# A change to a kernel

A Trainium2 kernel in raw Bass for eight cores. Each change is traced through the code before it is run; then its result is given, and at the end why.

## The inputs

From the reference program:

~~~python
kernel_name = 'mk_prb_d1_jaxref_4096_8fb84b'
def setup_inputs(seed: int = 0):
    np.random.seed(seed)
    _w = jnp.asarray
    def _L0_attn_setup():
        import jax, jax.numpy as jnp
        import numpy as np
        EMB = 4096
        HEADS = 32
        SCALE = 4
        D = EMB // HEADS
        HKV = HEADS // SCALE
        B, S = (2, 2048)
        key = jax.random.key(seed)
        ks = jax.random.split(key, 7)
        std = 0.02
        return {'x': jax.random.normal(ks[0], (B, S, EMB), jnp.float32), 'Wq': jax.random.normal(ks[1], (EMB, D, HEADS), jnp.float32) * std, 'bq': jnp.zeros((D, HEADS), jnp.float32), 'Wk': jax.random.normal(ks[2], (EMB, D, HKV), jnp.float32) * std, 'bk': jnp.zeros((D, HKV), jnp.float32), 'Wv': jax.random.normal(ks[3], (EMB, D, HKV), jnp.float32) * std, 'bv': jnp.zeros((D, HKV), jnp.float32)}
    _L0_attn_in = _L0_attn_setup()
    def _L0_ffn_setup():
        import jax, jax.numpy as jnp
        import numpy as np
        SCALING = 32.0 / 16.0
        def _dequantize(qweight, scales, zeros):
            high = (qweight >> 4).astype(jnp.float32)
            low = (qweight & 15).astype(jnp.float32)
            O, half = qweight.shape
            w = jnp.stack([high, low], axis=-1).reshape(O, half * 2)
            return w * scales.astype(jnp.float32)[:, None] + zeros.astype(jnp.float32)[:, None]
        key = jax.random.key(seed)
        ks = jax.random.split(key, 6)
        B, S, IN, OUT, R = (4, 2048, 4096, 4096, 16)
        x = jax.random.normal(ks[0], (B, S, IN), dtype=jnp.float32)
        qweight = jax.random.randint(ks[1], (OUT, IN // 2), 0, 256, dtype=jnp.int32)
        scales = (jax.random.uniform(ks[2], (OUT,), dtype=jnp.float32) * 0.01 + 0.0001).astype(jnp.float16)
        zeros = (jax.random.normal(ks[3], (OUT,), dtype=jnp.float32) * 0.05).astype(jnp.float16)
        lora_A = jax.random.normal(ks[4], (R, IN), dtype=jnp.float32) * (1.0 / np.sqrt(IN))
        lora_B = jax.random.normal(ks[5], (OUT, R), dtype=jnp.float32) * 0.01
        return {'x': x, 'qweight': qweight, 'scales': scales, 'zeros': zeros, 'lora_A': lora_A, 'lora_B': lora_B}
    _L0_ffn_in = _L0_ffn_setup()
    _d = {
        "L0_attn_x": _L0_attn_in["x"],
        "L0_attn_Wq": _L0_attn_in["Wq"],
        "L0_attn_bq": _L0_attn_in["bq"],
        "L0_attn_Wk": _L0_attn_in["Wk"],
        "L0_attn_bk": _L0_attn_in["bk"],
        "L0_attn_Wv": _L0_attn_in["Wv"],
        "L0_attn_bv": _L0_attn_in["bv"],
        "L0_ffn_qweight": _L0_ffn_in["qweight"],
        "L0_ffn_scales": _L0_ffn_in["scales"],
        "L0_ffn_zeros": _L0_ffn_in["zeros"],
        "L0_ffn_lora_A": _L0_ffn_in["lora_A"],
        "L0_ffn_lora_B": _L0_ffn_in["lora_B"],
    }
    _x0 = _d["L0_attn_x"]
    _d["L0_attn_x"] = jax.random.normal(jax.random.fold_in(jax.random.key(seed), 1), (1, 16384, 4096), dtype=_x0.dtype)
    del _x0
    return _d
~~~

## The kernel

This version passes the check below. Parts that the changes do not touch are left out, as marked.

~~~python
import numpy as np
import ml_dtypes
from contextlib import ExitStack
import concourse.bass as bass
import concourse.mybir as mybir
import concourse.bass_utils as _bu
from concourse.bass_utils import run_bass_kernel_spmd
if not getattr(_bu, "_ldw_patched", False):
    _orig_run_command = _bu.run_command
    def _run_command_ldw(cmd, *a, **kw):
        try:
            cmd = ["--enable-ldw-opt=true" if c == "--enable-ldw-opt=false" else c
# ... lines 13 to 21 left out
FP8 = mybir.dt.float8e4
I32 = mybir.dt.int32
U8 = mybir.dt.uint8
# ... lines 25 to 29 left out
TOKC = 2048
MT = TOKC // 128
KT = 32
# ... lines 33 to 38 left out
XS = 512.0
DENSE = (NU - MT) * KT
# ... lines 41 to 46 left out
def hit(s, off, period, n):
    q, r = divmod(s - off, period)
# ... lines 49 to 116 left out
LAST_AT = {OUT_AT[MT - 1, i // 2] + 3 + 5 * (i % 2): u for i, u in enumerate(LAST)}
# ... lines 118 to 140 left out
def build_program():
    nc = bass.Bass("TRN2", target_bir_lowering=False)
    xin = nc.dram_tensor("xin", [TOKC, 4096], F32, kind="ExternalInput").ap()
    wq = nc.dram_tensor("wq", [8192, 2048], F32, kind="ExternalInput").ap()
    wk = nc.dram_tensor("wk", [256, 16384], F32, kind="ExternalInput").ap()
    wv = nc.dram_tensor("wv", [256, 16384], F32, kind="ExternalInput").ap()
    qt = nc.dram_tensor("qt", [8192, 1024], I32, kind="ExternalInput").ap()
    aaug = nc.dram_tensor("aaug", [128, 544], F32, kind="ExternalInput").ap()
# ... lines 149 to 160 left out
    wqs_d = nc.dram_tensor("wqs_d", [256, 16384], BF16, kind="Internal").ap()
# ... lines 162 to 164 left out
    bd = nc.dram_tensor("bd", [1, 2048], BF16, kind="Internal").ap()
    od = nc.dram_tensor("od", [TOKC, 1152], F32, kind="Internal").ap()
    ogd = nc.dram_tensor("ogd", [TOKC, 1024], BF16, kind="Internal").ap()
    with ExitStack() as ctx:
        psum = lambda *a: ctx.enter_context(nc.psum_tensor(*a))
        XB = 16512
        TB = XB + 131072
        def sb(name, shape, dtype, off):
# ... lines 173 to 180 stand in the diff
        l1p = sb("l1p", [128, 128], F32, TB + 79872)
        sums = sb("sums", [128, 17], F32, TB + 81248)
        abf = sb("abf", [128, KT, 17], BF16, TB + 16384)
        tl = sb("tl", [128, 2, 512], F32, TB + 18432)
        xrl = sb("xrl", [128, 4, 512], F32, TB + 24576)
        xt0 = sb("xt0", [128, 4096], F32, TB + 32768)
        xt1 = sb("xt1", [128, 4096], F32, TB + 49152)
        xns = sb("xns", [128, 4096], BF16, TB + 65536)
        scl = sb("scl", [128, 512], F16, TB + 73728)
        bzl = sb("bzl", [128, 512], BF16, TB + 74752)
# ... lines 191 to 198 stand in the diff
        kbd = sb("kbd", [128, 4, 128], BF16, TB + 8704)
        qbd = sb("qbd", [128, 4, 128], BF16, TB + 9728)
        sel = sb("sel", [128, 4, 128], BF16, TB + 10752)
        et = sb("et", [128, 2048], BF16, TB + 11776)
# ... lines 203 to 205 left out
        ffw = sb("ffw", [128, 3, 4, 2048], U8, TB + 24576)
        raw = sb("raw", [128, 2, 1024], U8, TB + 49152)
# ... lines 208 to 211 left out
        fy = [sb(f"fy{i}", [128, 512], F32, TB + off) for i, off in
              enumerate((71680, 73728, 51200, 53248))]
        fz = [sb(f"fz{i}", [128, 512], F32, TB + off) for i, off in
              enumerate((0, 2048, 4096, 6144, 11776, 13824, 15872))]
# ... lines 216 to 222 left out
        stats = sb("stats", [128, 8, 6], F32, TB + 80992)
# ... lines 224 to 226 left out
        ogl = sb("ogl", [128, 2, 128], BF16, TB + 81248)
        pd = [psum("pd0", [128, 512], F32), psum("pd1", [128, 512], F32),
              psum("pd2", [128, 512], F32)]
        pa = psum("pa", [128, 512], F32)
# ... lines 231 to 237 stand in the diff
            return sems[-1]
        s_cst = sem("cst")
        s_br = sem("br")
# ... lines 241 to 247 stand in the diff
        s_yl = [sem(f"yl{i}") for i in range(4)]
        s_st = sem("st")
        s_sq = sem("sq")
        s_eps = sem("eps")
        s_rs = sem("rs")
        s_xn = sem("xn")
        s_tp = sem("tp")
        s_tv = sem("tv")
        s_ta = sem("ta")
        s_wl = [sem(f"wl{i}") for i in range(6)]
        s_wr = sem("wr")
# ... lines 259 to 265 stand in the diff
        s_wst = [sem("wst0"), sem("wst1")]
        s_abf = sem("abf")
        s_ones = sem("ones")
        s_lz = sem("lz")
        s_l1 = sem("l1")
        s_lp = sem("lp")
        s_ls = sem("ls")
        s_l1e = sem("l1e")
        s_rl = [sem(f"rl{i}") for i in range(8)]
        s_raw = [sem("raw0"), sem("raw1")]
        s_dq = sem("dq")
# ... lines 277 to 279 left out
        s_main = sem("main")
        s_t1 = sem("t1")
        s_l2 = sem("l2")
        s_t2 = sem("t2")
        s_xr = [sem("xr0"), sem("xr1"), sem("xr2")]
        s_add = sem("add")
# ... lines 286 to 311 left out
        for i, s_ in enumerate(sems):
            [nc.sync, nc.scalar, nc.vector, nc.tensor, nc.gpsimd][i % 5].sem_clear(s_)
        nc.all_engine_barrier()
        def oct_free(e, o):
            blk_i, part = divmod(o, 4)
            if part < 3:
                e.wait_ge(s_wr, 3 * blk_i + part + 1)
# ... lines 319 to 326 stand in the diff
            if u < MT:
                e.wait_ge(s_yl[u % 4], 16 * (u // 4 + 1))
            else:
                e.wait_ge(s_y[u % 3], 16 * nth(u, 3))
# ... lines 331 to 333 left out
        def sp_prog(e):
# ... lines 335 to 348 left out
                    wq_load(i + 2)
                if i % 2 == 1:
                    wq_store(i // 2)
            def y_store(u):
# ... lines 353 to 376 stand in the diff
            e.wait_ge(s_wl[3], 16)
# ... lines 378 to 383 stand in the diff
            e.wait_ge(s_wst[1], 16 * 16)
# ... lines 385 to 392 stand in the diff
                    e.wait_ge(s_B, 8 * (b - 1))
                for dst, src in ((kst, kd), (qst, qd)):
                    rows = src[b * 64:(b + 1) * 64, :].rearrange(
                        "(s t) (g d) -> (t g) s d", s=4, g=8)
# ... lines 397 to 405 left out
            def x_load(u):
# ... lines 407 to 409 left out
                e.dma_start(out=xr[:, u % 3, :],
                            in_=xin[m * 128:(m + 1) * 128, nb * 512:(nb + 1) * 512]
# ... lines 412 to 415 left out
            for s in range(-LEAD, DENSE + TAIL):
# ... lines 417 to 419 left out
                if nb is not None and nb >= 2:
                    if nb >= 3:
                        e.wait_ge(s_t1, 16 * (nb - 1))
                    e.dma_start(out=sc[:, nb % 2, :],
                                in_=scin[:, nb * 512:(nb + 1) * 512].to_broadcast([128, 512])
# ... lines 425 to 472 left out
        def pe_prog(e):
            def turn(m):
                for q in range(4):
                    e.wait_ge(s_xn, 2 * m + 1 + q // 2)
                    if m >= 1:
                        e.wait_ge(s_tv if q < 2 else s_ta, 2 * (m - 1) + q % 2 + 1)
                    for t in range(8):
                        k = 8 * q + t
                        ins = e.transpose(pt[q][:, t * 128:(t + 1) * 128],
                                          xns[:, k * 128:(k + 1) * 128], ident)
                    ins.then_inc(s_tp, 1)
            def bank0(u):
                b = (u + 2) % 3
                return ps[:, b * 512:(b + 1) * 512]
            def bank_free(n):
                if n < 3:
                    e.wait_ge(s_t2, MT - 2 + n)
                elif n == 3:
                    e.wait_ge(s_l1e, MT)
                else:
                    p = n - 4
                    if p < 32:
                        e.wait_ge(s_kq, p + 1)
                    elif p < 64:
                        e.wait_ge(s_ve, p - 31)
                    else:
                        e.wait_ge(s_kq, p - 31)
# ... lines 500 to 502 left out
            def low_rank_0(u):
                e.wait_ge(s_t1, u + 1)
                e.wait_ge(s_l1e, u + 1)
                if u == 0:
# ... lines 507 to 551 stand in the diff
                        oo = 4 * blk_i + o
                        if mg == 0:
                            oct_ready(oo)
                        for mm in range(4):
                            m = 4 * mg + mm
                            n = 16 * blk_i + m
                            if o == 0:
                                bank_free(n)
                            for kk in range(8):
                                k = 8 * o + kk
                                ins = e.matmul(ps[:, mm * 512:(mm + 1) * 512],
                                               xnT[:, k, m * 128:(m + 1) * 128],
                                               ring[:, (oo + 4) % 6 * 8 + kk, :],
                                               start=(k == 0), stop=(k == KT - 1))
                            if o == 3:
                                ins.then_inc(s_dm, 1)
                            if n == 1 and o == 0:
                                low_rank_0(MT - 1)
                        if mg == 3 and o < 3:
                            ins.then_inc(s_wr, 1)
            def dense_heads(blk_i):
                for tg in range(4):
                    for o in range(4):
                        oo = 4 * blk_i + o
                        if tg == 0:
                            oct_ready(oo)
                        for ct in range(4):
                            if o == 0:
                                bank_free(16 * blk_i + 4 * tg + ct)
                            for kk in range(8):
                                k = 8 * o + kk
                                ins = e.matmul(ps[:, ct * 512:(ct + 1) * 512],
                                               ring[:, (oo + 4) % 6 * 8 + kk,
                                                    ct * 128:(ct + 1) * 128],
                                               xnT[:, k, tg * 512:(tg + 1) * 512],
                                               start=(k == 0), stop=(k == KT - 1))
                            if o == 3:
                                ins.then_inc(s_dm, 1)
                        if tg == 3 and o < 3:
                            ins.then_inc(s_wr, 1)
# ... lines 592 to 597 left out
            def dense(s):
# ... lines 599 to 606 left out
                if c == 0 and q == 0:
                    if u >= MT + 3:
                        e.wait_ge(s_t2, u - 2)
                    else:
                        e.wait_ge(s_tv, 2 * MT)
                        e.wait_ge(s_ta, 2 * MT)
                if m == 0 and q == 0:
                    e.wait_ge(s_dq, 8 * nb + c + 1)
                k = 2 * c + q % 2 + 16 * (q // 2)
                hb = 2 * nb - 1 + c // 4
                ins = e.matmul(pd[u % 3][:, :], xnT[:, k, m * 128:(m + 1) * 128],
                               ffw[:, hb % 3, c % 4, q * 512:(q + 1) * 512].bitcast(FP8),
                               start=(c == 0 and q == 0), stop=(c == 7 and q == 3),
                               skip_group_check=True)
                if c == 7 and q == 3:
                    ins.then_inc(s_main, 1)
                elif m == 15 and q == 3 and c < 4:
                    ins.then_inc(s_fr, 1)
            def low_rank(u):
# ... lines 626 to 629 left out
                e.matmul(pd[u % 3][:, :], l1b[0:17, m * 128:(m + 1) * 128], bz[:, nb % 2, :],
                         start=True, stop=True, skip_group_check=True).then_inc(s_l2, 1)
            def scores(H):
# ... lines 633 to 636 left out
                else:
                    e.wait_ge(s_kq, 64)
                for j in (2 * hh, 2 * hh + 1):
                    ins = e.matmul(ps[:, j * 512:(j + 1) * 512],
                                   qst[32 * j:32 * j + 32, (g // 4) % 2, g % 4, :],
                                   kbd[32 * j:32 * j + 32].rearrange("p i e -> p (i e)"),
                                   start=True, stop=True, skip_group_check=True)
                ins.then_inc(s_A, 1)
            def turn_max(H):
                hh = H % 2
                e.wait_ge(s_mx, H + 1)
                e.matmul(ps[:, hh * 1024:hh * 1024 + 128], mx[:, hh, :], ident,
                         start=True, stop=True, skip_group_check=True).then_inc(s_mt, 1)
            def scores_t(H):
# ... lines 651 to 653 left out
                for j in (2 * hh, 2 * hh + 1):
                    e.matmul(ps[:, j * 512:(j + 1) * 512],
                             kst[32 * j:32 * j + 32, (g // 4) % 2, g % 4, :],
                             qbd[32 * j:32 * j + 32].rearrange("p i e -> p (i e)"),
                             start=True, stop=False, skip_group_check=True)
                if H == 0:
                    e.wait_ge(s_sel, 16)
                for i in range(4):
                    for j in (2 * hh, 2 * hh + 1):
                        ins = e.matmul(ps[:, j * 512 + i * 128:j * 512 + (i + 1) * 128],
                                       sel[32 * j:32 * j + 32, i, :], mts[32 * j:32 * j + 32, :],
                                       start=False, stop=True, skip_group_check=True)
                ins.then_inc(s_B, 1)
            def values(H):
                g, hh = divmod(H, 2)
                m = g // 8
                e.wait_ge(s_ex, H + 1)
                if H % 16 == 0:
                    e.wait_ge(s_v[m % 2], 32 * (m // 2 + 1))
                if hh == 0:
                    if g == 0:
                        e.wait_ge(s_zero, 2)
                        e.wait_ge(s_ones, 1)
                    else:
                        e.wait_ge(s_ev, g)
                for j in (2 * hh, 2 * hh + 1):
                    for i in range(4):
                        t = 4 * j + i
                        ins = e.matmul(pa[32 * i:32 * i + 9, j * 128:(j + 1) * 128],
                                       vt[:, m % 2, :, (g % 8) * 16 + t],
                                       et[:, t * 128:(t + 1) * 128],
                                       start=True, stop=True, skip_group_check=True)
                ins.then_inc(s_av, 1)
# ... lines 687 to 693 stand in the diff
                    if 1 <= k <= NH:
                        scores_t(k - 1)
                H = hit(s, S0 + AT_MT, HP, NH)
                if H is not None:
# ... lines 698 to 702 left out
        def dve_prog(e):
            def tile_stats(m, parts=None):
                if m >= 1:
                    e.wait_ge(s_st, 3 * m)
                for j in range(8):
# ... lines 708 to 715 stand in the diff
                e.wait_ge(s_st, 3 * m + 2)
                if m >= 1:
                    e.wait_ge(s_xn, 2 * m)
                e.wait_ge(s_sq, m + 1)
                e.reciprocal(rstd[:, 0:1], std).then_inc(s_st, 1)
                e.wait_ge(s_st, 3 * m + 3)
                e.tensor_scalar(rstd[:, 1:2], mv[:, 0:1], rstd[:, 0:1], -1.0, ALU.mult,
                                ALU.mult).then_inc(s_rs, 1)
            def tile_evict(m):
                for q in range(2):
                    e.wait_ge(s_tp, 4 * m + q + 1)
                    e.tensor_copy(xnT[:, 8 * q:8 * q + 8, m * 128:(m + 1) * 128],
                                  pt[q].rearrange("p (k t) -> p k t", k=8)).then_inc(s_tv, 1)
# ... lines 729 to 739 stand in the diff
                e.tensor_tensor(wraw[:, i % 2, 0:1024], wraw[:, i % 2, 0:1024],
                                wraw[:, i % 2, 1024:2048], ALU.add).then_inc(s_ws1, 1)
            def wq_sum2(i):
                q = i // 2
                e.wait_ge(s_ws1, i + 1)
                if i % 2 == 0 and q >= 2:
                    e.wait_ge(s_wst[q % 2], 16 * (q // 2))
                e.tensor_tensor(wsum[:, q % 2, i % 2, :], wraw[:, i % 2, 0:512],
# ... lines 748 to 754 stand in the diff
                                ALU.bitwise_and).then_inc(s_dq, 1)
            def split(n, half):
                nb, c = divmod(n, 8)
                hb = 2 * nb - 1 + c // 4
                src = raw[:, n % 2, :]
                if half == 1:
                    e.tensor_scalar(ffw[:, hb % 3, c % 4, 1024:2048], src, 15, None,
                                    ALU.bitwise_and).then_inc(s_dq, 1)
# ... lines 763 to 766 left out
                elif c < 4:
                    if nb >= 3:
                        e.wait_ge(s_main, 16 * (nb - 1))
# ... lines 770 to 773 left out
                e.tensor_scalar(ffw[:, hb % 3, c % 4, 0:1024], src, 4, None,
                                ALU.logical_shift_right)
            def parts_evict(m):
                e.wait_ge(s_l1, m + 1)
                if m >= 1:
                    e.wait_ge(s_ls, m)
                e.tensor_copy(l1p, ps[:, 1536:1664]).then_inc(s_lp, 1)
            def lora_evict(m):
                if m == 0:
                    e.wait_ge(s_cst, 80)
                    e.wait_ge(s_lz, 3)
                e.wait_ge(s_ls, m + 1)
                e.tensor_scalar(l1b[0:17, m * 128:(m + 1) * 128], ps[0:17, 1664:1792], lsc[:, 0:1],
                                None, ALU.mult).then_inc(s_l1e, 1)
            def scale_0(u):
                e.wait_ge(s_main, u + 1)
                if u == 0:
                    e.wait_ge(s_scl, 16)
                if u >= 2:
                    e.wait_ge(s_add, u - 1)
                b = (u + 2) % 3
                e.tensor_tensor(tl[:, u % 2, :], ps[:, b * 512:(b + 1) * 512], scl,
                                ALU.mult).then_inc(s_t1, 1)
            def add_low_0(u):
                e.wait_ge(s_l2, u + 1)
                e.wait_ge(s_t1, u + 1)
# ... lines 800 to 837 stand in the diff
            e.wait_ge(s_zero, 2)
            i = 0
            for mg in range(8):
                for _ in range(3 if mg else 0):
# ... lines 842 to 863 left out
            def row_max(H):
# ... lines 865 to 867 left out
                e.reduce_max(dst, ps[:, hh * 1024:(hh + 1) * 1024].rearrange(
                    "p (j i e) -> p j i e", j=2, i=4), axis=AX.X).then_inc(s_mx, 1)
            def max_rows(H):
# ... lines 871 to 875 left out
                mt = ps[p0:p0 + 64, hh * 1024:hh * 1024 + 128]
                e.tensor_copy(mts[p0:p0 + 64, :], mt).then_inc(s_r, 1)
            def scale(u):
                nb, m = divmod(u, MT)
                e.wait_ge(s_main, u + 1)
# ... lines 881 to 884 left out
                e.tensor_tensor(tt[:, u % 2, :], pd[u % 3][:, :], sc[:, nb % 2, :],
                                ALU.mult).then_inc(s_t1, 1)
            def add_low(u):
                e.wait_ge(s_l2, u + 1)
                e.wait_ge(s_t1, u + 1)
                e.tensor_tensor(tt[:, u % 2, :], pd[u % 3][:, :], tt[:, u % 2, :],
                                ALU.add).then_inc(s_t2, 1)
# ... lines 892 to 894 left out
            def attn_out(m, i):
# ... lines 896 to 903 left out
                e.tensor_tensor(og.rearrange("p (d h) -> p d h", h=8)[:, d, :],
                                ods[:, 0:8, d].rearrange("p h d -> p d h"),
                                ods[:, 8, d].unsqueeze(2).broadcast_to([128, 32, 8]),
                                ALU.mult).then_inc(s_og, 1)
            for s in range(DENSE + TAIL):
                H = hit(s, S0 + 1, HP, NH)
                if H is not None:
                    row_max(H)
                H = hit(s, S0 + AT_MT + 1, HP, NH)
# ... lines 913 to 925 left out
        def act_prog(e):
# ... lines 927 to 930 left out
            e.dma_start(out=sums, in_=sumin).then_inc(s_cst, 16)
            e.dma_start(out=bks, in_=bkin.rearrange("o (p c) -> p (o c)", p=128)
                        ).then_inc(s_br, 16)
            e.dma_start(out=bqs, in_=bqin.rearrange("o (j p c) -> p (o j) c", j=4, p=128)
                        ).then_inc(s_br, 16)
# ... lines 936 to 942 stand in the diff
                e.wait_ge(s_st, 3 * m + 2)
                e.activation(std, mv[:, 1:2], AF.Sqrt, bias=epsc,
                             scale=1.0 / (XS * XS)).then_inc(s_sq, 1)
                e.wait_ge(s_rs, m + 1)
# ... lines 947 to 953 stand in the diff
                    e.wait_ge(s_tp, 4 * m + q + 1)
                    e.activation(xnT[:, 8 * q:8 * q + 8, m * 128:(m + 1) * 128],
                                 pt[q].rearrange("p (k t) -> p k t", k=8),
                                 AF.Identity).then_inc(s_ta, 1)
            def kq_store(n):
                blk_i, r = divmod(n, 16)
# ... lines 960 to 966 stand in the diff
            for n in range(32, 64):
                vb, r = divmod(n - 32, 16)
                tg, ct = divmod(r, 4)
# ... lines 970 to 980 stand in the diff
                hh = H % 2
                e.wait_ge(s_B, H + 1)
                if H >= 2:
                    e.wait_ge(s_av, H - 1)
                e.activation(et[:, hh * 1024:(hh + 1) * 1024],
                             ps[:, hh * 1024:(hh + 1) * 1024], AF.Exp,
                             scale=INVSQ / (XS * XS)).then_inc(s_ex, 1)
# ... lines 988 to 999 left out
            for s in range(DENSE + TAIL):
                H = hit(s, S0 + HP + 1, HP, NH)
# ... lines 1002 to 1009 left out
            for i, u in enumerate(LAST):
                stored(e, u)
                e.dma_start(out=fz[i], in_=out_rows(u)).then_inc(s_zl[i], 16)
            for i, u in enumerate(LAST):
                e.wait_ge(s_zx, i + 1)
                e.dma_start(out=out_rows(u), in_=fz[i]).then_inc(s_zs, 16)
            e.wait_ge(s_zs, 16 * len(LAST))
        def pool_prog(e):
            e.memset(epsc, EPS / (XS * XS)).then_inc(s_eps, 1)
# ... lines 1019 to 1025 stand in the diff
                if o < 16:
                    src, nb = (wk, blk_i) if blk_i < 2 else (wv, blk_i - 2)
                else:
                    src, nb = wqs_d, blk_i - 4
                    for i in range(2):
                        e.wait_ge(s_wst[i], 16 * (8 * nb + 2 * part + 2))
                e.dma_start(out=ring[:, a * 8:(a + 1) * 8, :].rearrange("p k n -> p (k n)"),
                            in_=src[nb * 128:(nb + 1) * 128, part * 4096:(part + 1) * 4096]
                            ).then_inc(s_wl[o % 6], 16)
# ... lines 1035 to 1063 stand in the diff
                    e.wait_ge(s_xn, 2 * (MT - 1))
                    e.wait_ge(s_cp, MT - 1)
                    octet(0)
                    octet(1)
                if m == MT:
# ... lines 1069 to 1076 stand in the diff
            octet(4)
            for i in range(4):
                e.wait_ge(s_yl[i], 64)
            octet(5)
            for o in range(6, 24):
# ... lines 1082 to 1085 left out
            def raw_load(n):
                if n >= 2:
                    e.wait_ge(s_dq, n - 1)
                e.dma_start(out=raw[:, n % 2, :],
                            in_=qt[n * 128:(n + 1) * 128, :]).then_inc(s_raw[n % 2], 16)
# ... lines 1091 to 1105 left out
            def diagonal(g, dst, src, prior, prior_n):
# ... lines 1107 to 1110 left out
                e.tensor_tensor(dst, src[:, b % 2, g % 4, :].unsqueeze(1).broadcast_to([128, 4, 128]),
                                mask[:, 0:4].unsqueeze(2).broadcast_to([128, 4, 128]),
                                ALU.mult).then_inc(s_kb, 1)
            def add_x(u):
                nb, m = divmod(u, MT)
                e.wait_ge(s_xr[u % 3], 16 * nth(u, 3))
                if direct(u):
# ... lines 1118 to 1125 left out
                    e.tensor_tensor(y, y, a.unsqueeze(2).broadcast_to([128, 128, 4]),
                                    ALU.add).then_inc(s_add, 1)
                    e.wait_ge(s_add, ADDS[u] - 1)
                e.wait_ge(s_t2, u + 1)
                e.tensor_tensor(xr[:, u % 3, :], xr[:, u % 3, :], tt[:, u % 2, :],
                                ALU.add).then_inc(s_add, 1)
            def add_og(u):
# ... lines 1133 to 1137 left out
                e.tensor_tensor(y, y, og[:, nb * 128:(nb + 1) * 128].unsqueeze(2).broadcast_to(
                    [128, 128, 4]), ALU.add).then_inc(s_fx, 1)
            def add_last(u):
# ... lines 1141 to 1145 left out
                e.tensor_tensor(y, y, og[:, nb * 128:(nb + 1) * 128].unsqueeze(2).broadcast_to(
                    [128, 128, 4]), ALU.add).then_inc(s_zx, 1)
# ... lines 1148 to 1172 left out
def _host_layouts(Wq, bq, Wk, bk, Wv, bv, qweight, lora_A, lora_B):
# ... lines 1174 to 1191 left out
    return dict(wq=np.ascontiguousarray(wq_t), wk=np.ascontiguousarray(wk_t),
                wv=np.ascontiguousarray(wv_t), bqin=np.ascontiguousarray(bq_p),
                bkin=np.ascontiguousarray(bk_p), bvin=np.ascontiguousarray(bv_p),
                qt=np.ascontiguousarray(qt_t), aaug=np.ascontiguousarray(aaug_t),
                lorabt=np.ascontiguousarray(lora_B.T))
def _constants():
# ... lines 1198 to 1203 left out
    lsc = np.full((17, 1), 2.0 / XS, dtype=np.float32)
    lsc[16] = 1.0 / XS
    sums = (p[:, None] % 32 == np.arange(17)[None, :]).astype(np.float32)
    return dict(sumin=sums, identin=np.eye(128, dtype=BF), maskin=mask.astype(BF),
                selin=sel.reshape(128, 512).astype(BF), lscin=lsc)
def kernel(L0_attn_x, L0_attn_Wq, L0_attn_bq, L0_attn_Wk, L0_attn_bk, L0_attn_Wv,
# ... lines 1210 to 1221 left out
    for core in range(NCORES):
        m = dict(shared)
        m["xin"] = np.ascontiguousarray(x2[core * TOKC:(core + 1) * TOKC])
# ... lines 1225 to 1229 left out
~~~

## The check

Each version is built for the chip and then run in the instruction-level simulator with its race detector on. The run must end, and the outputs must be finite and agree with the reference within bounds. A version can fail by a data race, a semaphore race, a deadlock, NaN or inf, wrong values, a read of memory that it has not written, or a refusal by the build. The simulator fills memory that was never written with NaN and refuses most reads of bytes that still belong to an earlier tile. The race detector takes semaphore waits and drains, with what follows from them, as order. Queue order serves between TensorE's matmuls and transposes, except in the row-tile case below; on another engine it does not order a compute instruction's write after an earlier compute instruction's read, whatever the distance. It also counts as data races, when nothing orders them, two engines on one PSUM bank and 32-partition quadrant, reads included; two matmuls from different row tiles of one tiling mode into one bank and quadrant; and two Pool instructions in which different Q7 cores both read or both write the same 16 partitions, the cores being counted from each operand's start partition. A wait on an engine's compute instruction covers its earlier compute instructions. Most reads of SBUF or PSUM bytes last written under another tensor's name are refused, padding included.

## Change 1, to the kernel above

~~~diff
--- before.py
+++ after.py
@@ -173,8 +173,9 @@
             return nc.alloc_sbuf_tensor_at(name, shape, dtype, offset=off).ap()
         xnT = sb("xnT", [128, KT, TOKC], BF16, XB)
         ffw0 = sb("ffw0", [128, 2, 4, 2048], U8, TB)
-        rawl = [sb(f"rawl{i}", [128, 1024], U8, TB + off) for i, off in
-                enumerate([17472 + 1024 * i for i in range(6)] + [28672, 29696])]
+        rawl = sb("rawl", [128, KT, 4096], U8, XB)[:, 16:24, 2048:3072]
+        xts = sb("xts", [128, KT, 1024], F32, XB)
+        xt2, xt3 = xts[:, 0:8, 512:1024], xts[:, 8:16, 512:1024]
         bqs = sb("bqs", [128, 4, 8], F32, TB + 80640)
         bks = sb("bks", [128, 8], F32, TB + 80768)
         bsum = sb("bsum", [128, 2, 8], BF16, TB + 80800)
@@ -191,8 +192,8 @@
         ring = sb("ring", [128, 48, 512], BF16, TB)
         wraw = sb("wraw", [128, 2, 2048], F32, TB + 49152)
         wsum = sb("wsum", [128, 2, 2, 512], BF16, TB + 65536)
-        bias = sb("bias", [128, 4, 512], BF16, TB + 69632)
-        stg = sb("stg", [128, 2, 512], BF16, TB + 73728)
+        bias = sb("bias", [128, 2, 512], BF16, TB + 69632)
+        stg = sb("stg", [128, 4, 512], BF16, TB + 71680)
         kst = sb("kst", [128, 2, 4, 128], BF16, TB)
         qst = sb("qst", [128, 2, 4, 128], BF16, TB + 2048)
         vt = sb("vt", [128, 2, 9, 128], BF16, TB + 4096)
@@ -231,7 +232,13 @@
         ps = psum("ps", [128, 2048], F32)
         pt = [pd[0][:].bitcast(BF16), pd[1][:].bitcast(BF16), pd[2][:].bitcast(BF16),
               pa[:].bitcast(BF16)]
-        xt = [xt0, xt1]
+        xt01 = [xt0.rearrange("p (k n) -> p k n", k=8), xt1.rearrange("p (k n) -> p k n", k=8)]
+        def xt(m):
+            return (xt2, xt3)[m - 2] if m in (2, 3) else xt01[m % 2]
+        def x_sem(m):
+            return s_x[m] if m in (2, 3) else s_x[m % 2]
+        def x_cnt(m):
+            return 16 * (1 if m < 4 else m // 2)
         sems = []
         def sem(name):
             sems.append(ctx.enter_context(nc.semaphore("s_" + name)))
@@ -241,7 +248,7 @@
         s_bias = sem("bias")
         s_bst = sem("bst")
         s_bl = sem("bl")
-        s_x = [[sem(f"x{i}{j}") for j in range(4)] for i in range(2)]
+        s_x = [[sem(f"x{i}{j}") for j in range(4)] for i in range(4)]
         s_cp = sem("cp")
         s_scl = sem("scl")
         s_bzl = sem("bzl")
@@ -259,7 +266,7 @@
         s_dm = sem("dm")
         s_kq = sem("kq")
         s_ve = sem("ve")
-        s_sg = [sem("sg0"), sem("sg1")]
+        s_sg = [sem(f"sg{i}") for i in range(4)]
         s_wa = [sem("wa0"), sem("wa1")]
         s_ws1 = sem("ws1")
         s_ws = sem("ws")
@@ -319,8 +326,8 @@
             else:
                 e.wait_ge(s_dm, 16 * (blk_i + 1))
         def sg_free(e, n):
-            if n >= 2:
-                e.wait_ge(s_sg[n % 2], 16 * (n // 2))
+            if n >= 4:
+                e.wait_ge(s_sg[n % 4], 16 * (n // 4))
         def nth(u, n):
             return sum(1 for w in range(MT, u + 1) if w % n == u % n)
         def stored(e, u):
@@ -353,24 +360,28 @@
                 e.wait_ge(s_add, u + 1)
                 e.dma_start(out=out_rows(u), in_=xrl[:, u % 4, :]).then_inc(s_yl[u % 4], 16)
             for m in range(MT):
-                if m >= 2:
-                    e.wait_ge(s_xn, 2 * (m - 1))
-                    e.wait_ge(s_cp, m - 1)
+                if 3 <= m <= 5:
+                    e.wait_ge(s_rl[(1, 5, 7)[m - 3]], 16)
+                if m >= 4:
+                    p = m - 4 if m < 6 else m - 2
+                    e.wait_ge(s_xn, 2 * (p + 1))
+                    e.wait_ge(s_cp, p + 1)
                 for j in range(4):
-                    e.dma_start(out=xt[m % 2][:, j * 1024:(j + 1) * 1024],
-                                in_=xin[m * 128:(m + 1) * 128, j * 1024:(j + 1) * 1024]
-                                ).then_inc(s_x[m % 2][j], 16)
-                if m == 2:
+                    e.dma_start(out=xt(m)[:, 2 * j:2 * j + 2, :],
+                                in_=xin[m * 128:(m + 1) * 128, j * 1024:(j + 1) * 1024
+                                        ].rearrange("p (k n) -> p k n", k=2)
+                                ).then_inc(x_sem(m)[j], 16)
+                if m == 4:
                     e.dma_start(out=scl, in_=scin[:, 0:512].to_broadcast([128, 512])
                                 ).then_inc(s_scl, 16)
-                if m >= 4:
-                    y_store(m - 4)
-            y_store(12)
-            y_store(13)
+                if m >= 5:
+                    y_store(m - 5)
+            for u in range(11, 14):
+                y_store(u)
             e.wait_ge(s_tp, 4 * MT)
             e.wait_ge(s_bst, 16)
             e.dma_start(out=bias.rearrange("p a n -> p (a n)"),
-                        in_=bd.to_broadcast([128, 2048])).then_inc(s_bl, 16)
+                        in_=bd[:, 0:1024].to_broadcast([128, 1024])).then_inc(s_bl, 16)
             y_store(14)
             y_store(15)
             e.wait_ge(s_cp, MT)
@@ -378,6 +389,11 @@
             wq_load(0)
             wq_load(1)
             for i in range(64):
+                if i == 40:
+                    e.wait_ge(s_kq, 32)
+                    e.dma_start(out=bias.rearrange("p a n -> p (a n)"),
+                                in_=bd[:, 1024:2048].to_broadcast([128, 1024])
+                                ).then_inc(s_bl, 16)
                 wq_next(i)
             e.wait_ge(s_ws, 64)
             e.wait_ge(s_wst[0], 16 * 16)
@@ -385,8 +401,8 @@
             e.dma_start(out=sc[:, 1, :],
                         in_=scin[:, 512:1024].to_broadcast([128, 512])).then_inc(s_sc[1], 16)
             e.dma_start(out=xr[:, 1, :], in_=xin[0:128, 512:1024]).then_inc(s_xr[1], 16)
-            e.wait_ge(s_sg[0], 16 * 48)
-            e.wait_ge(s_sg[1], 16 * 48)
+            for i in range(4):
+                e.wait_ge(s_sg[i], 16 * 24)
             e.wait_ge(s_dm, 96)
             def kq_load(b):
                 if b >= 2:
@@ -507,45 +523,79 @@
                     e.wait_ge(s_bzl, 32)
                 e.matmul(bank0(u), l1b[:, u * 128:(u + 1) * 128], bzl,
                          start=True, stop=True, skip_group_check=True).then_inc(s_l2, 1)
-            for m in range(MT + 1):
+            def low_factors(u):
+                e.wait_ge(s_tv, 2 * (u + 1))
+                e.wait_ge(s_ta, 2 * (u + 1))
+                if u == 0:
+                    e.wait_ge(s_abf, 16)
+                    e.wait_ge(s_lz, 3)
+                else:
+                    e.wait_ge(s_l1e, u)
+                for k in range(KT):
+                    j = k % 4
+                    ins = e.matmul(ps[32 * j:32 * j + 17, 1536:1664], abf[:, k, :],
+                                   xnT[:, k, u * 128:(u + 1) * 128],
+                                   start=(k < 4), stop=(k >= KT - 4),
+                                   skip_group_check=True)
+                ins.then_inc(s_l1, 1)
+            def factor_sum(u):
+                e.wait_ge(s_lp, u + 1)
+                e.matmul(ps[0:17, 1664:1792], sums, l1p,
+                         start=True, stop=True, skip_group_check=True).then_inc(s_ls, 1)
+            def chunk_0(u, c):
+                if c == 0:
+                    e.wait_ge(s_tv, 2 * (u + 1))
+                    e.wait_ge(s_ta, 2 * (u + 1))
+                    if u >= 3:
+                        e.wait_ge(s_t2, u - 2)
+                if u == 0:
+                    e.wait_ge(s_dq, c + 1)
+                for q in range(4):
+                    k = 2 * c + q % 2 + 16 * (q // 2)
+                    ins = e.matmul(bank0(u), xnT[:, k, u * 128:(u + 1) * 128],
+                                   ffw0[:, c // 4, c % 4, q * 512:(q + 1) * 512].bitcast(FP8),
+                                   start=(c == 0 and q == 0), stop=(c == 7 and q == 3),
+                                   skip_group_check=True)
+                if c == 7:
+                    ins.then_inc(s_main, 1)
+            turn(0)
+            turn(1)
+            low_factors(0)
+            chunk_0(0, 0)
+            chunk_0(1, 0)
+            turn(2)
+            factor_sum(0)
+            chunk_0(0, 1)
+            chunk_0(1, 1)
+            low_factors(1)
+            chunk_0(2, 0)
+            chunk_0(2, 1)
+            factor_sum(1)
+            for c in range(2, 6):
+                for u in range(3):
+                    chunk_0(u, c)
+                if c == 2:
+                    low_factors(2)
+                if c == 3:
+                    factor_sum(2)
+            turn(3)
+            for u in range(3):
+                chunk_0(u, 6)
+                chunk_0(u, 7)
+                if u == 1:
+                    low_rank_0(0)
+            low_rank_0(1)
+            for m in range(4, MT + 1):
                 if m < MT:
                     turn(m)
-                if m >= 1:
-                    u = m - 1
-                    e.wait_ge(s_tv, 2 * m)
-                    e.wait_ge(s_ta, 2 * m)
-                    if u == 0:
-                        e.wait_ge(s_abf, 16)
-                        e.wait_ge(s_lz, 3)
-                    else:
-                        e.wait_ge(s_l1e, u)
-                    for k in range(KT):
-                        j = k % 4
-                        ins = e.matmul(ps[32 * j:32 * j + 17, 1536:1664], abf[:, k, :],
-                                       xnT[:, k, u * 128:(u + 1) * 128],
-                                       start=(k < 4), stop=(k >= KT - 4),
-                                       skip_group_check=True)
-                    ins.then_inc(s_l1, 1)
-                    if u >= 3:
-                        e.wait_ge(s_t2, u - 2)
-                    for c in range(8):
-                        if u == 0:
-                            e.wait_ge(s_dq, c + 1)
-                        if c == 3:
-                            e.wait_ge(s_lp, u + 1)
-                            e.matmul(ps[0:17, 1664:1792], sums, l1p,
-                                     start=True, stop=True,
-                                     skip_group_check=True).then_inc(s_ls, 1)
-                        if c == 4 and u >= 1:
-                            low_rank_0(u - 1)
-                        for q in range(4):
-                            k = 2 * c + q % 2 + 16 * (q // 2)
-                            ins = e.matmul(bank0(u), xnT[:, k, u * 128:(u + 1) * 128],
-                                           ffw0[:, c // 4, c % 4,
-                                                q * 512:(q + 1) * 512].bitcast(FP8),
-                                           start=(c == 0 and q == 0), stop=(c == 7 and q == 3),
-                                           skip_group_check=True)
-                    ins.then_inc(s_main, 1)
+                u = m - 1
+                low_factors(u)
+                for c in range(8):
+                    if c == 3:
+                        factor_sum(u)
+                    if c == 4:
+                        low_rank_0(u - 1)
+                    chunk_0(u, c)
             def dense_tokens(blk_i):
                 for mg in range(4):
                     for o in range(4):
@@ -687,7 +737,8 @@
             for s in range(DENSE + TAIL):
                 k = hit(s, S0, HP, NH + 2)
                 if k is not None:
-                    if k >= 2:
+                    if k >= 3 and k % 2 == 1:
+                        values(k - 3)
                         values(k - 2)
                     if k < NH:
                         scores(k)
@@ -708,8 +759,8 @@
                     if j == 4 and parts is not None:
                         parts_evict(parts)
                     if j % 2 == 0:
-                        e.wait_ge(s_x[m % 2][j // 2], 16 * (m // 2 + 1))
-                    ins = e.bn_stats(out=stats[:, j, :], in_=xt[m % 2][:, j * 512:(j + 1) * 512])
+                        e.wait_ge(x_sem(m)[j // 2], x_cnt(m))
+                    ins = e.bn_stats(out=stats[:, j, :], in_=xt(m)[:, j, :])
                 ins.then_inc(s_st, 1)
                 e.wait_ge(s_st, 3 * m + 1)
                 e.bn_aggr(out=mv, in_=stats).then_inc(s_st, 1)
@@ -729,11 +780,11 @@
             def kq_evict(n):
                 blk_i = n // 16
                 e.wait_ge(s_dm, n + 1)
-                if n == 0:
-                    e.wait_ge(s_bl, 16)
+                if n == 0 or n == 64:
+                    e.wait_ge(s_bl, 16 if n == 0 else 32)
                 sg_free(e, n)
-                e.tensor_tensor(stg[:, n % 2, :], ps[:, (n % 4) * 512:(n % 4 + 1) * 512],
-                                bias[:, blk_i if blk_i < 2 else blk_i - 2, :],
+                e.tensor_tensor(stg[:, n % 4, :], ps[:, (n % 4) * 512:(n % 4 + 1) * 512],
+                                bias[:, blk_i % 2, :],
                                 ALU.add).then_inc(s_kq, 1)
             def wq_sum1(i):
                 e.wait_ge(s_wa[i % 2], 16 * (i // 2 + 1))
@@ -748,7 +799,7 @@
                                 wraw[:, i % 2, 512:1024], ALU.add).then_inc(s_ws, 1)
             def split_0(n):
                 e.wait_ge(s_rl[n], 16)
-                src = rawl[n]
+                src = rawl[:, n, :]
                 e.tensor_scalar(ffw0[:, n // 4, n % 4, 0:1024], src, 4, None,
                                 ALU.logical_shift_right)
                 e.tensor_scalar(ffw0[:, n // 4, n % 4, 1024:2048], src, 15, None,
@@ -800,38 +851,58 @@
                 b = (u + 2) % 3
                 e.tensor_tensor(tl[:, u % 2, :], ps[:, b * 512:(b + 1) * 512], tl[:, u % 2, :],
                                 ALU.add).then_inc(s_t2, 1)
+            def bias_sums():
+                e.wait_ge(s_br, 32)
+                e.tensor_scalar(bsum[:, 0, :], bks, XS, None, ALU.mult).then_inc(s_bias, 1)
+                e.tensor_tensor(bqs[:, 0:2, :], bqs[:, 0:2, :], bqs[:, 2:4, :],
+                                ALU.add).then_inc(s_bias, 1)
+                e.wait_ge(s_bias, 2)
+                e.tensor_tensor(bqs[:, 0, :], bqs[:, 0, :], bqs[:, 1, :],
+                                ALU.add).then_inc(s_bias, 1)
+                e.wait_ge(s_bias, 3)
+                e.tensor_scalar(bsum[:, 1, :], bqs[:, 0, :], XS, None,
+                                ALU.mult).then_inc(s_bias, 1)
             e.memset(ps[:, 1536:1664], 0.0).then_inc(s_lz, 1)
             tile_stats(0)
-            e.wait_ge(s_br, 32)
-            e.tensor_scalar(bsum[:, 0, :], bks, XS, None, ALU.mult).then_inc(s_bias, 1)
-            e.tensor_tensor(bqs[:, 0:2, :], bqs[:, 0:2, :], bqs[:, 2:4, :],
-                            ALU.add).then_inc(s_bias, 1)
-            e.wait_ge(s_bias, 2)
-            e.tensor_tensor(bqs[:, 0, :], bqs[:, 0, :], bqs[:, 1, :],
-                            ALU.add).then_inc(s_bias, 1)
-            e.wait_ge(s_bias, 3)
-            e.tensor_scalar(bsum[:, 1, :], bqs[:, 0, :], XS, None,
-                            ALU.mult).then_inc(s_bias, 1)
             tile_stats(1)
             tile_evict(0)
-            for n in range(5):
-                split_0(n)
+            split_0(0)
+            parts_evict(0)
+            tile_stats(2)
             tile_evict(1)
-            for n in range(5, 8):
-                split_0(n)
-            for m in range(1, MT + 2):
-                if 3 <= m <= MT:
+            split_0(1)
+            tile_evict(2)
+            lora_evict(0)
+            split_0(2)
+            parts_evict(1)
+            split_0(3)
+            lora_evict(1)
+            tile_stats(3)
+            split_0(4)
+            parts_evict(2)
+            split_0(5)
+            lora_evict(2)
+            split_0(6)
+            split_0(7)
+            tile_evict(3)
+            tile_stats(4)
+            scale_0(0)
+            scale_0(1)
+            add_low_0(0)
+            add_low_0(1)
+            for m in range(4, MT + 2):
+                if 5 <= m <= MT:
                     tile_evict(m - 1)
-                if m >= 2:
-                    scale_0(m - 2)
+                scale_0(m - 2)
                 if m + 1 < MT:
                     tile_stats(m + 1, m - 1)
                 elif m <= MT:
                     parts_evict(m - 1)
                 if m <= MT:
                     lora_evict(m - 1)
-                if m >= 2:
-                    add_low_0(m - 2)
+                add_low_0(m - 2)
+                if m == 6:
+                    bias_sums()
             e.memset(mx, 0.0).then_inc(s_zero, 1)
             e.wait_ge(s_ta, 2 * MT)
             e.memset(pa[:, :], 0.0).then_inc(s_zero, 1)
@@ -936,7 +1007,7 @@
             e.wait_ge(s_eps, 1)
             e.activation(lnc[:, 4:5], epsc, AF.Sqrt)
             for m in range(MT):
-                if m == 2:
+                if m == 9:
                     e.wait_ge(s_bias, 4)
                     e.dma_start(out=bd.rearrange("o (a p c) -> p (o a) c", a=2, p=128),
                                 in_=bsum).then_inc(s_bst, 16)
@@ -947,7 +1018,8 @@
                 if m >= 1:
                     e.wait_ge(s_tp, 4 * m)
                 for h in range(2):
-                    e.activation(xns[:, h * 2048:(h + 1) * 2048], xt[m % 2][:, h:4096:2],
+                    e.activation(xns[:, h * 2048:(h + 1) * 2048].rearrange(
+                        "p (k n) -> p k n", k=8), xt(m)[:, :, h:512:2],
                                  AF.Identity, bias=rstd[:, 1:2],
                                  scale=rstd[:, 0:1]).then_inc(s_xn, 1)
                 for q in range(2, 4):
@@ -960,7 +1032,7 @@
                 dst, nb = (kd, blk_i) if blk_i < 2 else (qd, blk_i - 4)
                 e.wait_ge(s_kq, n + 1 if blk_i < 2 else n - 31)
                 e.dma_start(out=dst[r * 128:(r + 1) * 128, nb * 512:(nb + 1) * 512],
-                            in_=stg[:, n % 2, :]).then_inc(s_sg[n % 2], 16)
+                            in_=stg[:, n % 4, :]).then_inc(s_sg[n % 4], 16)
             for n in range(32):
                 kq_store(n)
             e.wait_ge(s_cst, 80)
@@ -970,11 +1042,11 @@
                 h = 4 * vb + ct
                 e.wait_ge(s_dm, n + 1)
                 sg_free(e, n)
-                e.activation(stg[:, n % 2, :], ps[:, (n % 4) * 512:(n % 4 + 1) * 512],
+                e.activation(stg[:, n % 4, :], ps[:, (n % 4) * 512:(n % 4 + 1) * 512],
                              AF.Identity, bias=bvs[:, h:h + 1], scale=1.0 / XS).then_inc(s_ve, 1)
                 e.wait_ge(s_ve, n - 31)
                 e.dma_start(out=vd[(n - 32) * 128:(n - 31) * 128, :],
-                            in_=stg[:, n % 2, :]).then_inc(s_sg[n % 2], 16)
+                            in_=stg[:, n % 4, :]).then_inc(s_sg[n % 4], 16)
             for n in range(64, 96):
                 kq_store(n)
             def exps(H):
@@ -1019,7 +1091,7 @@
             e.memset(bzl, 0.0).then_inc(s_lz, 1)
             e.memset(l1b, 0.0).then_inc(s_lz, 1)
             def raw_load_0(n):
-                e.dma_start(out=rawl[n], in_=qt[n * 128:(n + 1) * 128, :]).then_inc(s_rl[n], 16)
+                e.dma_start(out=rawl[:, n, :], in_=qt[n * 128:(n + 1) * 128, :]).then_inc(s_rl[n], 16)
             def octet(o):
                 a = (o + 4) % 6
                 blk_i, part = divmod(o, 4)
@@ -1035,29 +1107,31 @@
             def oct_landed(o):
                 e.wait_ge(s_wl[o % 6], 16 * (o // 6 + 1))
             def keep_x(m):
-                e.wait_ge(s_x[m % 2][0], 16 * (m // 2 + 1))
+                e.wait_ge(x_sem(m)[0], x_cnt(m))
                 if m >= 4:
                     stored(e, m - 4)
-                e.tensor_copy(xrl[:, m % 4, :], xt[m % 2][:, 0:512]).then_inc(s_cp, 1)
+                e.tensor_copy(xrl[:, m % 4, :], xt(m)[:, 0, :]).then_inc(s_cp, 1)
             def add_x_0(u):
                 e.wait_ge(s_t2, u + 1)
                 e.wait_ge(s_cp, u + 1)
                 e.tensor_tensor(xrl[:, u % 4, :], xrl[:, u % 4, :], tl[:, u % 2, :],
                                 ALU.add).then_inc(s_add, 1)
             keep_x(0)
-            e.wait_ge(s_x[0][3], 16)
-            for n in range(2):
+            e.dma_start(out=abf.rearrange("p k r -> p (k r)"), in_=aaug).then_inc(s_abf, 16)
+            keep_x(1)
+            e.wait_ge(s_x[2][2], 16)
+            for n in range(8):
                 raw_load_0(n)
-            e.dma_start(out=abf.rearrange("p k r -> p (k r)"), in_=aaug).then_inc(s_abf, 16)
-            e.wait_ge(s_x[1][1], 16)
-            for n in range(2, 8):
-                raw_load_0(n)
-            keep_x(1)
+            keep_x(2)
             e.wait_ge(s_lz, 3)
             e.dma_start(out=bzl[0:16, :], in_=lorabt[:, 0:512]).then_inc(s_bzl, 16)
             e.dma_start(out=bzl[16:17, :], in_=zrin[:, 0:512]).then_inc(s_bzl, 16)
-            e.wait_ge(s_dq, 8)
-            for m in range(1, MT + 2):
+            keep_x(3)
+            add_x_0(0)
+            add_x_0(1)
+            for m in range(4, MT + 2):
+                if m == 4:
+                    keep_x(4)
                 if m + 1 < MT:
                     keep_x(m + 1)
                 if m == MT - 2:
@@ -1069,8 +1143,7 @@
                     e.wait_ge(s_main, MT)
                     octet(2)
                     octet(3)
-                if m >= 2:
-                    add_x_0(m - 2)
+                add_x_0(m - 2)
             e.wait_ge(s_l1, MT)
             e.wait_ge(s_add, MT)
             oct_landed(3)
~~~

### Trace

**Step 1. The hunks in order.**
- `rawl` becomes a U8 view of xnT's bytes (rows k 16..23, bytes 2048..3071). `xt2` and `xt3` become an F32 view (rows 0..7 and 8..15, bytes 2048..4095).
- `bias` shrinks to 2 slots at TB+69632. `stg` grows to 4 slots at TB+71680.
- `xt(m)`, `x_sem`, `x_cnt` are new. `s_x` has 4 sets, `s_sg` has 4 semaphores, and `sg_free` uses depth 4.
- SP: new load waits, `y_store(m - 5)`, bias in two halves, and 24 stores per `s_sg`.
- PE: the first tiles are reordered into `low_factors`, `factor_sum`, `chunk_0`.
- PE: `values` runs in pairs at odd k.
- DVE: new opening order, and `bias_sums` at m = 6.
- ACT: the bias store moves to m = 9, with 3-D xns writes.
- Pool: new opening, and `e.wait_ge(s_dq, 8)` is removed.

**Step 2. x buffers and their counts.** Tiles 0, 4, 6, 8 … use xt0, and 1, 5, 7 … use xt1. `s_x[0]` reaches 16 at m=0, 32 at m=4 and 48 at m=6. `x_cnt` gives 16, 16*(4//2)=32 and 48, and m=15 gives 16*7 (tiles 1, 5, 7, 9, 11, 13, 15). These agree.
Reuse: m=4 waits for p=0 and m=5 for p=1. m=6 has p=4, so `s_xn` 10 and `s_cp` 5; m=15 has p=13. Each p is the previous owner. The bn_stats readers are covered because ACT's xns write waits for `s_rs`.

**Step 3. Shapes.** `xt(m)[:, 2*j:2*j+2, :]` is [128,2,512], matching the rearranged 1024 columns. `xt(m)[:, :, h:512:2]` is [128,8,256] into a [128,8,256] view of xns. Since 512 is even, the even/odd split matches the old `h:4096:2`. Partitions come from dim 0 alone, as the Trainium skill's SBUF page requires.

**Step 4. Can xnT evictions overwrite xt2, xt3 or rawl too early?** The views cover tokens 1024 upward, so m ≥ 8. `tile_evict(8)` (k 0..15, DVE) waits `s_tp` 33, which follows PE's wait on `s_xn` 17, covering ACT's reads of tiles 2 and 3. DVE's own bn_stats reads were passed through the `s_st` waits. Pool's `keep_x(2)` and `keep_x(3)` remain: SP waits `s_cp` 5 before loading tile 6, and `tile_stats(6)` waits for that load. That orders them.
ACT overwrites k 16..23 at m=8 after `s_rs` 9, an increment DVE issues after all eight `split_0`. Every xnT column is rewritten under xnT before PE reads it, since `low_factors(u)` waits both `s_tv` and `s_ta`. The name rule holds.

**Step 5. Removed `s_dq` 8 on Pool.** Old rawl overlapped tl (18432..22528) and xrl slots 2 and 3 (28672..32768). With rawl moved, no such overlap is left for the wait to guard.

**Step 6. Opening, walked for a cycle.**
PE runs `turn(0)`, `turn(1)` (needs `tile_evict(0)`), `low_factors(0)`, then `chunk_0(0,0)` (dq 1). DVE has done `split_0(0)`, and `parts_evict(0)` gets l1 = 1. `chunk_0(1,0)` waits tv 4; DVE does `tile_stats(2)`, then `tile_evict(1)`, whose `turn(1)` is past. `split_0(1)` follows, and `tile_evict(2)` gets `turn(2)`. `factor_sum(0)` needs lp 1, present; `lora_evict(0)` then gets ls 1.
`low_factors(1)` needs l1e 1. `factor_sum(1)` needs lp 2, given after `split_0(2)`. c=2 needs dq 3. `low_factors(2)` needs l1e 2. `parts_evict(2)` sits after `split_0(4)`, and c=3 needs only dq 4. c=5 needs dq 6, which precedes `lora_evict(2)`, whose `factor_sum(2)` was issued at c=3. `turn(3)` needs ACT's tile 3, whose stats precede. `low_rank_0(0)` needs t1 1: DVE reaches `scale_0(0)` after `tile_stats(4)`, which needs tile 4, requiring only rl[5], xn 2 and cp 1.
The raw loads need only `s_x[0][0]`, `s_x[1][0]` and `s_x[2][2]`, issued before SP waits on any `s_rl`. No cycle appears.

**Step 7. Steady state.** SP at m loads after `s_cp` m-1, meaning `keep_x(m-2)`, which needs `y_store(m-6)`, issued at SP trip m-1. For m=6: `keep_x(4)` needs `y_store(0)`, issued at m=5. For m=10: `keep_x(8)` needs `y_store(4)` at m=9, whose `add_x_0(4)` is on Pool trip 6, before `keep_x(8)` on trip 7. End: `keep_x(15)` needs `y_store(11)`, issued right after the loop. Octet 0 and 1 wait `s_xn` 30 and `s_cp` 15, which covers tile 14 in xt0.

**Step 8. PSUM.** `bank0(0..2)` are banks 2, 0, 1, so three interleaved groups never share a zero region. `chunk_0(3,0)` reuses bank 2 after `s_t2` 1. `low_rank_0(0)` writes bank 2 after `s_t1` 1. In bank 3, `low_factors` follows `s_l1e`, `factor_sum` follows `s_lp`, and DVE reads follow `s_l1` or `s_ls`. No group is open when `factor_sum` clears quadrant 0. No shared bank is touched unordered.

**Step 9. stg over scl, bzl, xns.** stg ends at 71680+4096 = 75776, bzl's end. `kq_evict(0)` waits `s_dm` 1, which PE gives at o=3, after `low_rank_0(MT - 1)` at n=1, o=0. That call waited for `s_t1` 16, so scl reads, bzl reads and all transposes of xns are finished. Slots: n=4 waits s_sg[0] 16, n=64 waits 256 (16 stores, n=0..60), and 96/4 = 24 stores each.

**Step 10. bias halves.** `bsum` is ready at DVE m=6, ACT stores it at m=9, and SP waits `s_bst`. The second half waits `s_kq` 32, after every reader of blocks 0 and 1; `kq_evict(64)` waits `s_bl` 32. Blocks 4 and 5 index slots 0 and 1, which hold columns 1024..2047. Can SP's i=40 stall DVE? At most 21 sums (7×3) stand in the printed mg loop, fewer than the 42 loads issued by then. The later DVE order is left out.
One open point: slot bytes 69632..71680 now stay live to n=95, while SP loads sc[1] and xr[1] before the `s_sg` waits. Their offsets are left out, so no overlap is shown.

**Step 11. values in pairs.** k=3 runs 0 and 1; the last k = NH+1, with NH even (two halves per g), runs NH-2 and NH-1. `exps(2)` needs av 1: `values(0)` precedes `scores_t(2)` in the same slot. `exps(3)` needs av 2, given at k=3.
At even k, `scores(k)` loses the preceding `values(k-2)` wait on `s_ex` k-1. Its own condition is in left-out lines; the visible `else: e.wait_ge(s_kq, 64)` is the other branch of some bank-free wait. No fault can be shown from print.

**Step 12. Weighing.** No printed line gives a fault. The riskiest new access is xt2/xt3 inside xnT, closed by `e.wait_ge(s_cp, p + 1)` through tile 6's load and by `s_tp`. Remaining doubt sits in unseen offsets around the bias slots and the unseen wait in `scores`. The forecast is a pass.

Verdict before the run: it passes the check (chance of passing: 77 in 100).

### Result

The version passed the check. It also gave the right result on a Trainium2 chip.

## Why change 1 passed

A near version read memory that it had not written, or went out of bounds:

~~~text
RuntimeError: Attempt to read data for sbuf tensor xnT_43 (id: 6) accessed memory that's uninitialized
~~~

From that version to this one:

~~~diff
--- before.py
+++ after.py
@@ -375,7 +375,7 @@
                     e.dma_start(out=scl, in_=scin[:, 0:512].to_broadcast([128, 512])
                                 ).then_inc(s_scl, 16)
-                if m >= 6:
-                    y_store(m - 6)
-            for u in range(10, 14):
+                if m >= 5:
+                    y_store(m - 5)
+            for u in range(11, 14):
                 y_store(u)
             e.wait_ge(s_tp, 4 * MT)
@@ -544,6 +544,9 @@
                          start=True, stop=True, skip_group_check=True).then_inc(s_ls, 1)
             def chunk_0(u, c):
-                if c == 0 and u >= 3:
-                    e.wait_ge(s_t2, u - 2)
+                if c == 0:
+                    e.wait_ge(s_tv, 2 * (u + 1))
+                    e.wait_ge(s_ta, 2 * (u + 1))
+                    if u >= 3:
+                        e.wait_ge(s_t2, u - 2)
                 if u == 0:
                     e.wait_ge(s_dq, c + 1)
~~~

The place easiest to break is tile order on TensorE. The opening runs `turn(0)`, `turn(1)`, `low_factors(0)`, `chunk_0(0, 0)`, `chunk_0(1, 0)`, so tile 1's columns of `xnT` are multiplied before `low_factors(1)`. Up to then PE has only waited for `s_tv` 2 and `s_ta` 2, which cover tile 0. DVE reaches `tile_evict(1)` only after `split_0(0)`, `parts_evict(0)` and `tile_stats(2)`. `chunk_0(2, 0)` likewise precedes `low_factors(2)`.

This version makes `chunk_0` wait itself at `c == 0`: `e.wait_ge(s_tv, 2 * (u + 1))` and the same on `s_ta`, which are 4 and 4 for tile 1 and 6 and 6 for tile 2. The near version had only `if c == 0 and u >= 3:` with the `s_t2` wait, so no wait held tile 1. Of tile 2 only DVE's half was held, because `low_factors(1)` waits for `s_l1e` 1, which DVE gives after `tile_evict(2)`; ACT's half was not. Its message names `xnT_43` as uninitialized. It names no instruction; the reader is likely `chunk_0(1, 0)`, at columns 128 to 255. The other hunk removes a second fault, which the message does not report: with `y_store(m - 6)`, SP would issue `y_store(0)` only after its wait for `s_cp` 5 at m = 6, and `keep_x(4)`, which gives that count, waits for `y_store(0)`.

In the kernel before the change, the `s_tv` and `s_ta` waits stood ahead of each tile's low-rank and main matmuls alike. The Trainium skill's architecture page says that the engines run in parallel and synchronize only through semaphores, so each consumer of evicted columns needs a wait that covers its own tile's evictions before its first read.

The trace in hindsight. The forecast was right. Step 6 decided it, with "`chunk_0(1,0)` waits tv 4", though only as part of a search for a cycle; it never said that this wait guards the first read.

Step 4 is false in "Every xnT column is rewritten under xnT before PE reads it, since `low_factors(u)` waits": for tiles 1 and 2 `chunk_0` reads first, guarded by its own waits for 4 and 6. For tile 0 and tiles 3 to 15 the reason holds.

Step 5 is false in one detail: the old `rawl` pieces at 28672 and 29696 end at 30720, so they overlapped only slot 2 of `xrl` (28672..30720), not slot 3. Its conclusion stands.

Step 10 rested on left-out offsets and loop bodies, step 11 on the left-out start of `scores`. The simulator pass settles both doubts for the checker; the right result on the chip speaks for that run.

To carry over. When matmuls of several tiles are interleaved so that one tile's main product runs before the step that used to wait for its evictions, find the first reader of each tile and check that its waits cover that tile's evictions by both evicting engines.
